# A change to a kernel

A Trainium2 kernel in raw Bass. Each change is traced through the code before it is run; then its result is given, and at the end why.

## The inputs

From the reference program:

~~~python
kernel_name = 'mk_lm_tower_d1_tok_ids768_r4_ff0b1b'
~~~

The reference program's inputs, by name, type and shape:

~~~text
x: int32 [8, 256]
L0_tok_emb: float32 [8000, 192]
L0_tok_Wq: float32 [192, 768]
L0_tok_bq: float32 [768]
L0_tok_Wk: float32 [192, 768]
L0_tok_bk: float32 [768]
L0_tok_Wv: float32 [192, 768]
L0_tok_bv: float32 [768]
L0_tok_Wo: float32 [768, 192]
L0_tok_bo: float32 [192]
L0_tok_W1: float32 [192, 768]
L0_tok_b1: float32 [768]
L0_tok_W2: float32 [768, 192]
L0_tok_b2: float32 [192]
L0_tok_ln1_w: float32 [256, 192]
L0_tok_ln1_b: float32 [256, 192]
L0_tok_ln2_w: float32 [256, 192]
L0_tok_ln2_b: float32 [256, 192]
L0_attn_qkv_w: float32 [576, 192]
L0_attn_qkv_b: float32 [576]
L0_attn_proj_w: float32 [192, 192]
L0_attn_proj_b: float32 [192]
L0_attn_q_norm_w: float32 [16]
L0_attn_k_norm_w: float32 [16]
L0_ffn_gamma_in: float32 [192]
L0_ffn_slots1: float32 [8, 16, 192]
L0_ffn_gamma2: float32 [8, 192]
L0_ffn_w_slot2: float32 [8, 192, 768]
L0_ffn_w1: float32 [8, 4, 192, 1024]
L0_ffn_b1: float32 [8, 4, 1024]
L0_ffn_w2: float32 [8, 4, 512, 192]
L0_ffn_b2: float32 [8, 4, 192]
~~~

## The kernel

This version passes the check below. Parts that the changes do not touch are left out, as marked.

~~~python
from contextlib import ExitStack
import numpy as np
import concourse.bass as bass
from concourse import mybir
ALU = mybir.AluOpType
ACT = mybir.ActivationFunctionType
AX = mybir.AxisListType
F32 = mybir.dt.float32
BF16 = mybir.dt.bfloat16
U32 = mybir.dt.uint32
P = 128
BATCH, SEQ, DIM = 8, 256, 192
HALF = DIM // 2
AUG = HALF + 1
TILES = BATCH * SEQ // P
TPS = SEQ // P
TOK_HID = 768
HC = TOK_HID // P
HEADS, HDIM = 12, 16
QUADS, QH = 3, 4
PARTS = 6
KS = PARTS * HDIM
KM = KS + 2 * QH
SUM = HDIM
GROUP = 64
GPS = SEQ // GROUP
NGROUPS = BATCH * GPS
E1, S1, E2 = 8, 16, 4
MEAN = 4
HID = 512
REST = DIM - P
BUFS = 8
EARLY = 4
ROWS = 4
W = 2
WIDE = 4
STEPS = BATCH // W
ROOT = float(DIM) ** 0.5
# ... lines 39 to 43 left out
ds = bass.ds
# ... lines 45 to 50 left out
class Shared:
    def __init__(self):
        self.t = {}
        self.own, self.before = [], []
# ... lines 55 to 57 left out
        self.before, self.before_scope = self.own, self.own_scope
        self.own, self.own_scope = [], ExitStack()
    def stage_semaphore(self, semaphore):
        s = self.own_scope.enter_context(semaphore)
# ... lines 62 to 66 left out
def fold_weights(nc, g):
    g.next_stage()
    with ExitStack() as ctx:
        sb = lambda name, shape, dt=F32: ctx.enter_context(nc.sbuf_tensor(name, shape, dt))
        sem = lambda name: g.stage_semaphore(nc.semaphore(name))
# ... lines 72 to 74 left out
        w1_t = sb("w1_t", [P, HC, DIM + 1])
        wo = sb("wo", [P, HC, DIM])
        w2 = sb("w2", [P, HC, DIM])
# ... lines 78 to 83 stand in the diff
        slots_rn = sb("slots_rn", [P, 1])
        loaded_qk = sem("loaded_qk")
        loaded_v = sem("loaded_v")
# ... lines 87 to 89 left out
        zeroed = sem("zeroed")
# ... lines 91 to 95 left out
        slots_normed = sem("slots_normed")
# ... lines 97 to 113 left out
        def _(pool):
            pool.dma_start(g.ids[:, :], g.d["ids"]).then_inc(g.ids_loaded, 16)
            nc.gpsimd.memset(g.ident[:, :], 0.0).then_inc(ident_zeroed, 1)
            nc.gpsimd.memset(g.average[:, :], 1.0 / MEAN).then_inc(masks_zeroed, 1)
# ... lines 118 to 141 left out
        def _(act):
# ... lines 143 to 145 left out
            act.dma_start(slots_raw[:, :], g.d["slots1"]).then_inc(loaded_slots, 16)
            nc.scalar.preload_act_table_set(EXP_LN)
            act.wait_ge(loaded_slots, 16)
            nc.scalar.activation(slots_sq[:, :], slots_raw[:, :], ACT.Square,
                                 accum_out=slots_ss[:, :]).then_inc(slots_squared, 1)
# ... lines 151 to 155 left out
            nc.scalar.activation(slots_rn[:, :], slots_ln[:, :], ACT.Exp, scale=-0.5).then_inc(slots_rooted, 1)
        @block.tensor
        def _(pe):
# ... lines 159 to 163 left out
                last.then_inc(folded, 1)
            pe.wait_ge(zeroed, 1)
            pe.wait_ge(row_set, 1)
# ... lines 167 to 177 stand in the diff
                    bank = g.ps[2 + 2 * n + c]
                    for j in range(HC):
                        last = nc.tensor.matmul(bank[0:AUG, 0:DIM], lhs[:, j, c * HALF:c * HALF + AUG],
                                                rhs[:, j, :], start=(j == 0), stop=(c == 0 and j == HC - 1))
                    if c == 1:
                        last = nc.tensor.matmul(bank[0:AUG, 0:DIM], last_row[:, :], tail_bias[:, n, :],
# ... lines 184 to 186 left out
        def _(dve):
# ... lines 188 to 192 left out
            nc.vector.memset(last_row[:, :], 0.0).then_inc(zeroed, 1)
            nc.vector.memset(g.mean_all[:, :], 1.0 / P).then_inc(g.consts_set, 1)
            dve.wait_ge(zeroed, 1)
            nc.vector.memset(last_row[:, HALF:AUG], 1.0).then_inc(row_set, 1)
            for s in range(WIDE):
                nc.vector.memset(g.xt[s][HALF:AUG, :, :], 1.0).then_inc(g.ones_set, 1)
# ... lines 199 to 212 stand in the diff
    with ExitStack() as ctx:
        def sb(name, shape, dt=F32):
            return [ctx.enter_context(nc.sbuf_tensor(f"{name}{s}", shape, dt)) for s in range(WIDE)]
        sem = lambda name: g.stage_semaphore(nc.semaphore(name))
# ... lines 217 to 226 left out
        bn = sb("bn", [P, TPS, 6])
        one = lambda name, shape: ctx.enter_context(nc.sbuf_tensor(name, shape, F32))
# ... lines 229 to 239 left out
        def at(i, s, per=1, n=1):
            return (WIDE * i + s) * per + n
# ... lines 242 to 256 left out
        def _(pool):
# ... lines 258 to 273 left out
            for r in range(2):
                for s in range(2):
                    rows = g.k_t[s][KS:KM, :, :].rearrange("p (q h) n -> p q h n", h=QH)
# ... lines 277 to 292 left out
            def turn(i, ahead):
                for s in range(WIDE):
                    pe.wait_ge(tok["placed"], at(i, s))
                    if ahead:
                        pe.wait_ge(tok["gelued"], WIDE * (i - 1) + s + 1)
                    for c in range(2):
                        for t in range(TPS):
                            last = nc.tensor.transpose(
                                g.ps[2 * s][0:HALF, c * SEQ + t * P:c * SEQ + (t + 1) * P],
                                placed[s][:, t, c * HALF:(c + 1) * HALF], g.ident[:, :])
                    last.then_inc(tok["turned"], 1)
# ... lines 304 to 381 left out
            def root(i, which):
                n = norms(i, which)
                act.wait_ge(tok["var_ready"], n)
                nc.scalar.activation(log_var[:, :], neg_var[:, :], ACT.Ln, bias=g.eps5[:, :], scale=-1.0
                                     ).then_inc(tok["logged"], 1)
                act.wait_ge(tok["logged"], n)
                nc.scalar.activation(rstd[:, :], log_var[:, :], ACT.Exp, scale=-0.5).then_inc(tok["rooted"], 1)
# ... lines 389 to 508 left out
def attention(nc, g):
    g.next_stage()
    QK = 2 * TPS * HEADS
    with ExitStack() as ctx:
        sb = lambda name, shape, dt=F32: ctx.enter_context(nc.sbuf_tensor(name, shape, dt))
        sem = lambda name: g.stage_semaphore(nc.semaphore("att_" + name))
        q_t, k_t, val, ident_b, weight = g.q_t, g.k_t, g.val, g.ident_b, g.qk_weight
        bn = sb("att_bn", [P, TPS, 6])
        mv = sb("att_mv", [P, TPS, 2])
        log_v = sb("att_log", [P, TPS])
# ... lines 519 to 534 left out
        x_t, mixed_t = g.xt[0:2], g.xt[2]
        S = {n: sem(n) for n in (
            "stats", "mean_var", "logged", "rooted", "normed", "x_turned", "x_kept", "qk_made", "v_made",
            "v_kept", "squared", "summed", "rms_logged", "rms_rooted", "scaled", "weighted", "part1",
            "rem1", "part2", "part3", "q_copied", "k_copied", "filled", "fill_kept_v", "fill_kept_s",
            "max_scored", "maxed", "max_hi", "max_rem", "max_lo", "max_turned", "max_kept",
            "scored", "exped", "mixed", "out_kept", "out_turned", "inverted", "divided", "mixed_turned",
# ... lines 542 to 842 left out
        def _(dve):
# ... lines 844 to 941 left out
            def keep_max(n, s, q):
                count = QUADS * n + q
# ... lines 944 to 957 left out
            def add(n):
# ... lines 959 to 963 left out
            def body(n, s, first=False, stat=True, make=True, fill=True):
# ... lines 965 to 1001 left out
        def _(pool):
            def weigh(n):
                for t in range(TPS):
                    pool.wait_ge(S["scaled"], 2 * n + t + 1)
                    q_part = qk[:, 2 * t * HEADS:(2 * t + 1) * HEADS, :]
                    nc.gpsimd.tensor_tensor(q_part, q_part,
                                            weight[:, :].unsqueeze(1).broadcast_to((P, HEADS, HDIM)), ALU.mult
                                            ).then_inc(S["weighted"], 1)
# ... lines 1010 to 1012 left out
            def body(n, s, first=False, stat=True, make=True, fill=True):
                if make:
                    weigh(n + 2)
            schedule(pool, prologue, body, lambda n, s: None)
# ... lines 1017 to 1267 stand in the diff
                load_slot2(sp, g, 0, s)
            for n in range(EARLY):
                load_expert(sp, g, n)
# ... lines 1271 to 1279 stand in the diff
def load_expert(sp, g, n):
    b = n % BUFS
    sp.dma_start(g.w1[b][:, :], g.d["w1"][n // E2, n % E2]).then_inc(g.w1_loaded[b], 16)
    sp.dma_start(g.w2[b][:, :, :], g.d["w2e"][n // E2, n % E2]).then_inc(g.w2_loaded[b], 16)
def second_slots(nc, g):
    g.next_stage()
    with ExitStack() as ctx:
        def sb(name, shape, dt=F32):
            return [ctx.enter_context(nc.sbuf_tensor(f"ss_{name}{s}", shape, dt)) for s in range(W)]
        sem = lambda name: g.stage_semaphore(nc.semaphore("ss_" + name))
        mean_k = sb("mean_k", [HALF, 2, P])
        square = sb("square", [P, DIM])
        ss = sb("ss", [P, E2])
        log_s = sb("log_s", [P, E2])
        factor = sb("factor", [P, E2])
        se = sb("se", [P, E2, DIM])
        weight, loaded = g.w_slot2, g.w_slot2_loaded
        S = {n: [sem(f"{n}{s}") for s in range(W)] for n in (
            "means", "made", "squared", "logged", "rooted", "normed", "turned", "kept_v", "kept_s")}
# ... lines 1299 to 1321 left out
        def _(pe):
# ... lines 1323 to 1332 left out
            def turn(i, s):
                pe.wait_ge(S["normed"][s], i + 1)
                pe.wait_ge(S["kept_v"][s], i)
                pe.wait_ge(S["kept_s"][s], i)
                for c in range(2):
                    for e in range(E2):
                        last = nc.tensor.transpose(g.ps[4 * s + 2 + c][0:HALF, e * P:(e + 1) * P],
                                                   se[s][:, e, c * HALF:(c + 1) * HALF], g.ident[:, :])
                last.then_inc(S["turned"][s], 1)
# ... lines 1342 to 1348 left out
        def _(act):
            def root(i, s):
                act.wait_ge(S["made"][s], i + 1)
                for e in range(E2):
                    act.wait_ge(S["squared"][s], E2 * i + e)
                    nc.scalar.activation(square[s][:, :],
                                         g.ps[4 * s + e // 2][:, (e % 2) * DIM:(e % 2 + 1) * DIM], ACT.Square,
                                         accum_out=ss[s][:, e:e + 1]).then_inc(S["squared"][s], 1)
                act.wait_ge(S["squared"][s], E2 * (i + 1))
                nc.scalar.activation(log_s[s][:, :], ss[s][:, :], ACT.Ln, scale=1.0 / DIM,
                                     bias=g.eps_dim[:, :]).then_inc(S["logged"][s], 1)
                act.wait_ge(S["logged"][s], i + 1)
                nc.scalar.activation(factor[s][:, :], log_s[s][:, :], ACT.Exp, scale=-0.5
                                     ).then_inc(S["rooted"][s], 1)
            def keep(i, s):
                act.wait_ge(S["turned"][s], i + 1)
                nc.scalar.nop(nofuse=True)
                nc.scalar.copy(dest(i, s, 1), source(s, 1)).then_inc(S["kept_s"][s], 1)
# ... lines 1367 to 1376 left out
            def keep(i, s):
                dve.wait_ge(S["turned"][s], i + 1)
                nc.vector.nop(nofuse=True)
                nc.vector.tensor_copy(dest(i, s, 0), source(s, 0)).then_inc(S["kept_v"][s], 1)
# ... lines 1381 to 1387 left out
def second_dispatch(nc, g):
    g.next_stage()
    with ExitStack() as ctx:
        def sb(name, shape, dt=F32):
            return [ctx.enter_context(nc.sbuf_tensor(f"sd_{name}{s}", shape, dt)) for s in range(W)]
        sem = lambda name: g.stage_semaphore(nc.semaphore("sd_" + name))
        yn = sb("yn", [P, GPS, DIM])
        yn_t = [w[:, :, 0:GPS * P] for w in g.w_slot2]
        logits = sb("logits", [P, GPS, P])
# ... lines 1397 to 1402 left out
        comb = sb("comb", [P, GPS, P])
        disp_t = sb("disp_t", [P, GPS, P])
        disp = sb("disp", [P, GPS, P])
        S = {n: sem(n) for n in (
            "yn_turned", "yn_kept_s", "yn_kept_v", "logits_made", "masked", "row_maxed",
            "row_exped", "row_inverted", "combined", "logits_turned", "col_maxed", "col_exped",
            "col_inverted", "dispatched", "disp_turned", "disp_kept", "weights_made", "weights_kept",
            "inputs_kept_s", "inputs_kept_v")}
        fetched = [sem(f"fetched{s}") for s in range(W)]
        inputs_made = [sem(f"inputs_made{s}") for s in range(W)]
        at = lambda i, s, per=1: (W * i + s + 1) * per
# ... lines 1414 to 1568 left out
        def sb(name, shape, dt=F32):
            return [ctx.enter_context(nc.sbuf_tensor(f"ex_{name}{u}", shape, dt)) for u in range(2)]
# ... lines 1571 to 1573 left out
        rows = [ctx.enter_context(nc.sbuf_tensor(f"ex_rows{u}", [P, DIM], F32)) for u in range(ROWS)]
        g.w1 += [ctx.enter_context(nc.sbuf_tensor(f"w1_{b}", [P, 3 * HID], F32)) for b in range(EARLY, BUFS)]
        g.w2 += [ctx.enter_context(nc.sbuf_tensor(f"w2_{b}", [P, HID // P, DIM], F32)) for b in range(EARLY, BUFS)]
        S = {n: sem(n) for n in ("hidden", "gelued", "acted", "made", "kept")}
# ... lines 1578 to 1653 left out
            def keep(n):
                dve.wait_ge(S["made"], n + 1)
                if n >= ROWS:
                    dve.wait_ge(written[n % ROWS], 16 * (n // ROWS))
                nc.vector.tensor_copy(rows[n % ROWS][:, :], out_bank(n)[:, 0:DIM]).then_inc(S["kept"], 1)
# ... lines 1659 to 1667 left out
def combine(nc, g):
    g.next_stage()
    with ExitStack() as ctx:
        def sb(name, shape, dt=F32):
            return [ctx.enter_context(nc.sbuf_tensor(f"co_{name}{s}", shape, dt)) for s in range(WIDE)]
        sem = lambda name: g.stage_semaphore(nc.semaphore("co_" + name))
        rows = sb("rows", [P, GPS, DIM])
        mix = sb("mix", [P, SEQ])
        final = sb("final", [P, TPS, DIM])
        S = {n: sem(n) for n in ("biased_even", "biased_odd", "fetched", "added")}
        mixed = [sem(f"mixed{s}") for s in range(WIDE)]
        stored = [sem(f"stored{s}") for s in range(WIDE)]
        at = lambda i, s: WIDE * i + s + 1
# ... lines 1681 to 1725 left out
        def _(sp):
            g.clear_before(sp)
            with sp.Fori(0, BATCH // WIDE) as i:
                for s in range(WIDE):
                    sp.wait_ge(S["added"], at(i, s))
                    sp.dma_start(g.out[:, ds((WIDE * i + s) * TPS, TPS), :], final[s][:, :, :]
                                 ).then_inc(stored[s], 16)
            for s in range(WIDE):
                sp.wait_ge(stored[s], 16 * BATCH // WIDE)
def tower(nc, d, out):
    g = Shared()
    g.d, g.out = d, out
    with ExitStack() as ctx:
        sb = lambda name, shape, dt=F32: ctx.enter_context(nc.sbuf_tensor(name, shape, dt))
        sem = lambda name: ctx.enter_context(nc.semaphore(name))
        g.psum = ctx.enter_context(nc.psum_tensor("banks", [P, 8, 512], F32))
        g.ps = [g.psum[:, n, :] for n in range(8)]
        g.h = sb("h", [P, TILES, DIM])
        g.ident = sb("ident", [P, P])
        g.average = sb("average", [P, P // MEAN])
# ... lines 1746 to 1752 stand in the diff
        g.w2_loaded = [sem(f"w2_loaded{b}") for b in range(BUFS)]
        g.scratch = nc.dram_tensor("rows_scratch", (E1, E2, P, DIM), F32, kind="Internal").ap()
        g.ids_loaded, g.gathered, g.operands_loaded = sem("ids_loaded"), sem("gathered"), sem("operands_loaded")
        g.ident_made, g.masks_made, g.consts_set = sem("ident_made"), sem("masks_made"), sem("consts_set")
        g.folds_ready, g.ones_set = sem("folds_ready"), sem("ones_set")
        def operands(scope, names):
            for n in names:
                g.t[n] = scope.enter_context(nc.sbuf_tensor(n + "_sb", list(d[n].shape), F32))[
# ... lines 1761 to 1781 left out
        g.yn = sb("yn_all", [P, NGROUPS, DIM])
        g.w_slot2 = [sb(f"w_slot2_{s}", [HALF, 2, E2 * DIM]) for s in range(W)]
        g.w_slot2_loaded = [sem(f"w_slot2_loaded{s}") for s in range(W)]
        g.comb_t = sb("comb_t", [P, BATCH * SEQ])
        g.means_t = sb("means_t", [HALF, 2, E1, NGROUPS, MEAN])
# ... lines 1787 to 1845 left out
~~~

## The check

Each version is built for the chip and then run in the instruction-level simulator with its race detector on. The run must end, and the outputs must be finite and agree with the reference within bounds. A version can fail by a data race, a semaphore race, a deadlock, NaN or inf, wrong values, a read of memory that it has not written, or a refusal by the build. The simulator fills memory that was never written with NaN and refuses most reads of bytes that still belong to an earlier tile.

## Change 1, to the kernel above

~~~diff
--- before.py
+++ after.py
@@ -78,6 +78,7 @@
         tail_bias = sb("tail_bias", [1, 2, DIM])
         last_row = sb("last_row", [1, AUG])
         slots_raw = sb("slots_raw", [P, DIM])
+        slots_two = sb("slots_two", [P, 2 * DIM])
         slots_sq = sb("slots_sq", [P, DIM])
         slots_ss = sb("slots_ss", [P, 1])
         slots_ln = sb("slots_ln", [P, 1])
@@ -167,11 +168,11 @@
             pe.wait_ge(loaded_bias, 16)
             for n, (lhs, rhs, loaded) in enumerate(((wv_t, wo, loaded_v), (w1_t, w2, loaded_1))):
                 if n == 1:
-                    pe.wait_ge(slots_normed, 1)
+                    pe.wait_ge(slots_normed, 2)
                     pe.wait_ge(g.ident_made, 1)
-                    for c in range(2):
-                        last = nc.tensor.transpose(g.ps[6][0:HALF, c * P:(c + 1) * P],
-                                                   slots_raw[:, c * HALF:(c + 1) * HALF], g.ident[:, :])
+                    for c in range(3):
+                        last = nc.tensor.transpose(g.ps[6][:, c * P:(c + 1) * P],
+                                                   slots_two[:, c * P:(c + 1) * P], g.ident[:, :])
                     last.then_inc(slots_turned, 1)
                 pe.wait_ge(loaded, 32)
                 for c in range(2):
@@ -199,14 +200,15 @@
             for n, fold in enumerate((g.qk_fold, g.vo_fold, g.mlp_fold)):
                 if n == 1:
                     dve.wait_ge(slots_rooted, 1)
-                    nc.vector.tensor_scalar(slots_raw[:, :], slots_raw[:, :], slots_rn[:, :], ROOT, ALU.mult,
-                                            ALU.mult).then_inc(slots_normed, 1)
+                    for c in range(2):
+                        nc.vector.tensor_scalar(slots_two[:, c * DIM:(c + 1) * DIM], slots_raw[:, :], slots_rn[:, :],
+                                                ROOT, ALU.mult, ALU.mult).then_inc(slots_normed, 1)
                 for c in range(2):
                     dve.wait_ge(folded, 2 * n + c + 1)
                     nc.vector.tensor_copy(fold[:, c, :], g.ps[2 * n + c][0:AUG, 0:fold.shape[2]]
                                           ).then_inc(g.folds_ready, 1)
             dve.wait_ge(slots_turned, 1)
-            nc.vector.tensor_copy(g.phi_t[:, :, :], g.ps[6][0:HALF, 0:2 * P].rearrange("p (c n) -> p c n", c=2)
+            nc.vector.tensor_copy(g.phi_t[:, :, :], g.ps[6][:, 0:3 * P].rearrange("p (c n) -> p c n", c=3)
                                   ).then_inc(g.folds_ready, 1)
 def token_mixer(nc, g):
     g.next_stage()
@@ -1017,251 +1019,268 @@
 def first_slots(nc, g):
     g.next_stage()
     with ExitStack() as ctx:
-        def sb(name, shape, dt=F32):
-            return [ctx.enter_context(nc.sbuf_tensor(f"fs_{name}{s}", shape, dt)) for s in range(WIDE)]
+        def sb(name, shape, count):
+            return [ctx.enter_context(nc.sbuf_tensor(f"fs_{name}{s}", shape, F32)) for s in range(count)]
         sem = lambda name: g.stage_semaphore(nc.semaphore("fs_" + name))
-        bn = sb("bn", [P, TPS, 6])
         one = lambda name, shape: ctx.enter_context(nc.sbuf_tensor("fs_" + name, shape, F32))
-        mv = one("mv", [P, WIDE * TPS, 2])
-        log_v = one("log_v", [P, WIDE * TPS])
-        factor = one("factor", [P, WIDE * TPS])
-        centred = sb("centred", [P, TPS, DIM])
-        x = sb("x", [P, TPS, DIM])
-        x_t = sb("x_t", [HALF, 2, SEQ])
-        neg_slot = sb("neg_slot", [P, GPS])
-        neg_tok = sb("neg_tok", [P, TPS])
-        disp_t = sb("disp_t", [P, SEQ])
-        disp_sum = sb("disp_sum", [P, GPS])
-        comb = sb("comb", [P, TPS, P])
-        comb_sum = sb("comb_sum", [P, TPS])
-        comb_inv = sb("comb_inv", [P, TPS])
-        disp = sb("disp", [P, GPS, P])
-        square = sb("square", [P, DIM])
-        slot_ss = sb("slot_ss", [P, GPS])
-        eps_part = sb("eps_part", [P, GPS])
-        slot_var = sb("slot_var", [P, GPS])
-        slot_log = sb("slot_log", [P, GPS])
-        slot_fac = sb("slot_fac", [P, GPS])
-        yn = sb("yn", [P, GPS, DIM])
-        mean_rows = sb("mean_rows", [P, DIM])
+        NX, NC = 4, 3
+        bn = one("bn", [P, BATCH, TPS, 6])
+        mv = one("mv", [P, BATCH * TPS, 2])
+        log_v = one("log_v", [P, BATCH * TPS])
+        factor = one("factor", [P, BATCH * TPS])
+        centred = sb("centred", [P, TPS, DIM], 2)
+        x = sb("x", [P, TPS * (DIM + 1)], NX)
+        x_t = sb("x_t", [P, 3, P], 2)
+        neg_slot = one("neg_slot", [P, BATCH, GPS])
+        neg_tok = one("neg_tok", [P, BATCH, TPS])
+        disp_t = sb("disp_t", [P, SEQ], 2)
+        comb = sb("comb", [P, TPS, P], NC)
+        comb_sum = one("comb_sum", [P, BATCH, TPS])
+        comb_inv = one("comb_inv", [P, BATCH, TPS])
+        disp = sb("disp", [P, TPS, P], 2)
+        square = one("square", [P, GPS, DIM])
+        slot_sum = one("slot_sum", [P, BATCH, GPS])
+        slot_ss = one("slot_ss", [P, BATCH, GPS])
+        eps_part = one("eps_part", [P, BATCH, GPS])
+        slot_var = one("slot_var", [P, BATCH, GPS])
+        slot_log = one("slot_log", [P, BATCH, GPS])
+        slot_fac = one("slot_fac", [P, BATCH, GPS])
+        mean_rows = sb("mean_rows", [P, DIM], 2)
         S = {n: sem(n) for n in (
-            "stats", "mean_var", "logged", "rooted", "centred", "weighted", "turned", "kept", "logits",
+            "ones_set", "stats", "mean_var", "logged", "rooted", "centred", "weighted", "turned", "kept", "logits",
             "slot_maxed", "tok_maxed", "disp_exped", "comb_exped", "inverted", "combined", "disp_turned",
-            "comb_turned", "disp_kept", "comb_kept", "slots_made", "squared", "eps_made", "var_made",
-            "slot_logged", "slot_rooted", "slots_normed", "stored", "means_made", "mean_rows_kept",
-            "means_turned", "means_kept", "zeroed")}
-        at = lambda i, s, per=1: (WIDE * i + s + 1) * per
+            "comb_turned", "disp_kept", "comb_kept", "slots_made", "squared", "sums_kept", "eps_made", "var_made",
+            "slot_logged", "slot_rooted", "slots_normed", "means_made", "mean_rows_kept",
+            "means_turned", "means_kept")}
+        MEANS, BY_SLOT, BY_TOKEN, TURN = 0, 1, 2, 3
+        SLOTS = lambda n: (4 + 2 * (n % 2), 5 + 2 * (n % 2))
+        FEATS = lambda t: slice(1 + t * DIM, 1 + (t + 1) * DIM)
+        AND_ONE = lambda t: slice(t * (DIM + 1), (t + 1) * (DIM + 1))
+        def slots_of(n, gr):
+            t = gr // 2
+            first = t * (DIM + 1) + 1 - t
+            return g.ps[SLOTS(n)[gr % 2]][:, first:first + DIM]
+        def chunks(t):
+            return ((slice(0, P), 2 * t), (slice(0, REST) if t == 0 else slice(REST, P), 1))
         block = ctx.enter_context(nc.Block())
         @block.tensor
         def _(pe):
-            pe.wait_ge(S["zeroed"], 2 * WIDE)
-            with pe.Fori(0, BATCH // WIDE) as i:
-                for s in range(WIDE):
-                    pe.wait_ge(S["weighted"], at(i, s))
-                    for c in range(2):
-                        for t in range(TPS):
-                            last = nc.tensor.transpose(
-                                g.ps[2 * s][0:HALF, c * SEQ + t * P:c * SEQ + (t + 1) * P],
-                                x[s][:, t, c * HALF:(c + 1) * HALF], g.ident[:, :])
-                    last.then_inc(S["turned"], 1)
-                for s in range(WIDE):
-                    pe.wait_ge(S["kept"], at(i, s))
-                    bank = g.ps[2 * s + 1]
-                    for c in range(2):
-                        nc.tensor.matmul(bank[:, 0:SEQ], g.phi_t[:, c, :], x_t[s][0:HALF, c, :],
-                                         start=(c == 0), stop=(c == 1))
-                    for t in range(TPS):
-                        for c in range(2):
-                            last = nc.tensor.matmul(bank[:, SEQ + t * P:SEQ + (t + 1) * P],
-                                                    x_t[s][0:HALF, c, t * P:(t + 1) * P], g.phi_t[:, c, :],
-                                                    start=(c == 0), stop=(c == 1))
-                    last.then_inc(S["logits"], 1)
-                for s in range(WIDE):
-                    pe.wait_ge(S["disp_exped"], at(i, s, GPS))
-                    for t in range(TPS):
-                        last = nc.tensor.transpose(g.ps[2 * s][:, t * P:(t + 1) * P],
-                                                   disp_t[s][:, t * P:(t + 1) * P], g.ident[:, :])
-                    last.then_inc(S["disp_turned"], 1)
-                for s in range(WIDE):
-                    pe.wait_ge(S["combined"], at(i, s))
-                    for t in range(TPS):
-                        last = nc.tensor.transpose(g.ps[2 * s + 1][:, t * P:(t + 1) * P], comb[s][:, t, :],
-                                                   g.ident[:, :])
-                    last.then_inc(S["comb_turned"], 1)
-                for s in range(WIDE):
-                    pe.wait_ge(S["disp_kept"], at(i, s, 2))
-                    pe.wait_ge(S["comb_kept"], at(i, s))
-                    for gr in range(GPS):
-                        t = gr // 2
-                        last = nc.tensor.matmul(g.ps[2 * s + gr % 2][:, t * DIM:(t + 1) * DIM],
-                                                disp[s][:, gr, :], x[s][:, t, :], start=True, stop=True)
-                    last.then_inc(S["slots_made"], 1)
-                for s in range(WIDE):
-                    pe.wait_ge(S["slots_normed"], at(i, s, GPS))
-                    for gr in range(GPS):
-                        m0 = gr * (P // MEAN)
-                        last = nc.tensor.matmul(g.ps[2 * s + 1][m0:m0 + P // MEAN, 0:DIM], g.average[:, :],
-                                                yn[s][:, gr, :], start=True, stop=True)
-                    last.then_inc(S["means_made"], 1)
-                for s in range(WIDE):
-                    pe.wait_ge(S["mean_rows_kept"], at(i, s))
-                    for c in range(2):
-                        last = nc.tensor.transpose(g.ps[2 * s][0:HALF, c * P:(c + 1) * P],
-                                                   mean_rows[s][:, c * HALF:(c + 1) * HALF], g.ident[:, :])
-                    last.then_inc(S["means_turned"], 1)
+            def turn(n):
+                pe.wait_ge(S["weighted"], n + 1)
+                if n >= 2:
+                    pe.wait_ge(S["disp_kept"], n - 1)
+                for c in range(3):
+                    last = nc.tensor.transpose(g.ps[TURN][:, c * P:(c + 1) * P],
+                                               x[n % NX][:, 1 + c * P:1 + (c + 1) * P], g.ident[:, :])
+                last.then_inc(S["turned"], 1)
+            def logits(n):
+                pe.wait_ge(S["kept"], n + 1)
+                pe.wait_ge(S["disp_exped"], GPS * n)
+                pe.wait_ge(S["comb_exped"], TPS * n)
+                for t in range(TPS):
+                    for part in range(2):
+                        for to_slots in (True, False):
+                            of = t if to_slots else 1 - t
+                            rows, c = chunks(of)[part]
+                            of_x, of_phi = x_t[n % 2][rows, c, :], g.phi_t[rows, c, :]
+                            bank, lhs, rhs = (BY_SLOT, of_phi, of_x) if to_slots else (BY_TOKEN, of_x, of_phi)
+                            last = nc.tensor.matmul(g.ps[bank][:, of * P:(of + 1) * P], lhs, rhs,
+                                                    start=(part == 0 and t == 0), stop=(part == 1),
+                                                    skip_group_check=True)
+                last.then_inc(S["logits"], 1)
+            def turn_comb(n):
+                pe.wait_ge(S["combined"], n + 1)
+                pe.wait_ge(S["kept"], min(n + 3, BATCH))
+                for t in range(TPS):
+                    last = nc.tensor.transpose(g.ps[TURN][:, t * P:(t + 1) * P], comb[n % NC][:, t, :], g.ident[:, :])
+                last.then_inc(S["comb_turned"], 1)
+            def turn_disp(n):
+                pe.wait_ge(S["disp_exped"], GPS * (n + 1))
+                pe.wait_ge(S["kept"], min(n + 2, BATCH))
+                pe.wait_ge(S["comb_kept"], n)
+                for t in range(TPS):
+                    last = nc.tensor.transpose(g.ps[TURN][:, t * P:(t + 1) * P],
+                                               disp_t[n % 2][:, t * P:(t + 1) * P], g.ident[:, :])
+                last.then_inc(S["disp_turned"], 1)
+            def make_slots(n):
+                pe.wait_ge(S["disp_kept"], n + 1)
+                pe.wait_ge(S["slots_normed"], GPS * (n - 1) if n else 0)
+                for t in range(TPS):
+                    for half in range(2):
+                        rows = slice(GROUP * half, GROUP * (half + 1))
+                        last = nc.tensor.matmul(g.ps[SLOTS(n)[half]][:, AND_ONE(t)], disp[n % 2][rows, t, :],
+                                                x[n % NX][rows, AND_ONE(t)], start=True, stop=True)
+                last.then_inc(S["slots_made"], 1)
+            def make_means(n):
+                pe.wait_ge(S["slots_normed"], GPS * (n + 1))
+                pe.wait_ge(S["means_kept"], 2 * n)
+                for gr in range(GPS):
+                    m0 = gr * (P // MEAN)
+                    last = nc.tensor.matmul(g.ps[MEANS][m0:m0 + P // MEAN, 0:DIM], g.average[:, :],
+                                            g.yn[:, n * GPS + gr, :], start=True, stop=True)
+                last.then_inc(S["means_made"], 1)
+            def turn_means(n):
+                pe.wait_ge(S["mean_rows_kept"], n + 1)
+                for c in range(2):
+                    last = nc.tensor.transpose(g.ps[MEANS][0:HALF, 2 * P + c * P:2 * P + (c + 1) * P],
+                                               mean_rows[n % 2][:, c * HALF:(c + 1) * HALF], g.ident[:, :])
+                last.then_inc(S["means_turned"], 1)
+            pe.wait_ge(S["ones_set"], 2 * NX)
+            turn(0)
+            for n in range(BATCH + 4):
+                if n < BATCH:
+                    logits(n)
+                if 0 <= n - 2 < BATCH:
+                    turn_comb(n - 2)
+                if 0 <= n - 3 < BATCH:
+                    turn_means(n - 3)
+                if 0 <= n - 1 < BATCH:
+                    turn_disp(n - 1)
+                if n + 1 < BATCH:
+                    turn(n + 1)
+                if 0 <= n - 1 < BATCH:
+                    make_slots(n - 1)
+                if 0 <= n - 2 < BATCH:
+                    make_means(n - 2)
         @block.scalar
         def _(act):
             act.wait_ge(g.consts_set, 2)
-            def root(i):
-                act.wait_ge(S["mean_var"], at(i, WIDE - 1, TPS))
-                nc.scalar.activation(log_v[:, :], mv[:, :, 1], ACT.Ln, scale=1.0 + 1e-6 / DIM,
+            def root(pair):
+                cols = slice(2 * pair * TPS, 2 * (pair + 1) * TPS)
+                act.wait_ge(S["mean_var"], 2 * (pair + 1) * TPS)
+                nc.scalar.activation(log_v[:, cols], mv[:, cols, 1], ACT.Ln, scale=1.0 + 1e-6 / DIM,
                                      bias=g.eps_norms[:, :]).then_inc(S["logged"], 1)
-                act.wait_ge(S["logged"], i + 1)
-                nc.scalar.activation(factor[:, :], log_v[:, :], ACT.Exp, scale=-0.5).then_inc(S["rooted"], 1)
-            def body(i, more):
-                for s in range(WIDE):
-                    act.wait_ge(S["turned"], at(i, s))
-                    nc.scalar.copy(x_t[s][0:HALF, :, :], g.ps[2 * s][0:HALF, :].rearrange("p (c n) -> p c n", c=2)
-                                   ).then_inc(S["kept"], 1)
-                for s in range(WIDE):
-                    act.wait_ge(S["slot_maxed"], at(i, s))
-                    act.wait_ge(S["tok_maxed"], at(i, s))
-                    for gr in range(GPS):
-                        cols = slice(gr * GROUP, (gr + 1) * GROUP)
-                        nc.scalar.activation(disp_t[s][:, cols], g.ps[2 * s + 1][:, cols], ACT.Exp,
-                                             bias=neg_slot[s][:, gr:gr + 1], accum_out=disp_sum[s][:, gr:gr + 1]
-                                             ).then_inc(S["disp_exped"], 1)
-                    for t in range(TPS):
-                        nc.scalar.activation(comb[s][:, t, :], g.ps[2 * s + 1][:, SEQ + t * P:SEQ + (t + 1) * P],
-                                             ACT.Exp, bias=neg_tok[s][:, t:t + 1],
-                                             accum_out=comb_sum[s][:, t:t + 1]).then_inc(S["comb_exped"], 1)
-                if more:
-                    root(i + 1)
-                for s in range(WIDE):
-                    act.wait_ge(S["disp_turned"], at(i, s))
-                    for half in range(2):
-                        rows = slice(GROUP * half, GROUP * (half + 1))
-                        nc.scalar.copy(disp[s][rows, half::2, :],
-                                       g.ps[2 * s][rows, 0:SEQ].rearrange("p (t n) -> p t n", t=TPS)
-                                       ).then_inc(S["disp_kept"], 1)
-                def root_slots(s):
-                    act.wait_ge(S["var_made"], at(i, s))
-                    nc.scalar.activation(slot_log[s][:, :], slot_var[s][:, :], ACT.Ln, scale=1.0 / DIM
-                                         ).then_inc(S["slot_logged"], 1)
-                    act.wait_ge(S["slot_logged"], at(i, s))
-                    nc.scalar.activation(slot_fac[s][:, :], slot_log[s][:, :], ACT.Exp, scale=-0.5
-                                         ).then_inc(S["slot_rooted"], 1)
-                for s in range(WIDE):
-                    act.wait_ge(S["slots_made"], at(i, s))
-                    for gr in range(GPS):
-                        t = gr // 2
-                        act.wait_ge(S["squared"], at(i, s, GPS) - GPS + gr)
-                        nc.scalar.activation(square[s][:, :],
-                                             g.ps[2 * s + gr % 2][:, t * DIM:(t + 1) * DIM], ACT.Square,
-                                             accum_out=slot_ss[s][:, gr:gr + 1]).then_inc(S["squared"], 1)
-                    if s:
-                        root_slots(s - 1)
-                root_slots(WIDE - 1)
-                for s in range(WIDE):
-                    act.wait_ge(S["means_made"], at(i, s))
-                    nc.scalar.copy(mean_rows[s][:, :], g.ps[2 * s + 1][:, 0:DIM]).then_inc(S["mean_rows_kept"], 1)
-                for s in range(WIDE):
-                    nc.scalar.nop(nofuse=True)
-                    nc.scalar.copy(g.yn[:, ds((WIDE * i + s) * GPS, GPS), :], yn[s][:, :, :]
-                                   ).then_inc(S["stored"], 1)
+                act.wait_ge(S["logged"], pair + 1)
+                nc.scalar.activation(factor[:, cols], log_v[:, cols], ACT.Exp, scale=-0.5).then_inc(S["rooted"], 1)
+            def keep(n):
+                act.wait_ge(S["turned"], n + 1)
+                if n >= 2:
+                    act.wait_ge(S["logits"], n - 1)
+                nc.scalar.copy(x_t[n % 2][:, :, :], g.ps[TURN][:, 0:3 * P].rearrange("p (c n) -> p c n", c=3)
+                               ).then_inc(S["kept"], 1)
+            def disp_exp(n):
+                act.wait_ge(S["slot_maxed"], n + 1)
+                if n >= 2:
+                    act.wait_ge(S["disp_turned"], n - 1)
+                for gr in range(GPS):
+                    cols = slice(gr * GROUP, (gr + 1) * GROUP)
+                    nc.scalar.activation(disp_t[n % 2][:, cols], g.ps[BY_SLOT][:, cols], ACT.Exp,
+                                         bias=neg_slot[:, n, gr:gr + 1]).then_inc(S["disp_exped"], 1)
+            def comb_exp(n):
+                act.wait_ge(S["tok_maxed"], n + 1)
+                if n >= NC:
+                    act.wait_ge(S["comb_turned"], n - NC + 1)
+                for t in range(TPS):
+                    nc.scalar.activation(comb[n % NC][:, t, :], g.ps[BY_TOKEN][:, t * P:(t + 1) * P], ACT.Exp,
+                                         bias=neg_tok[:, n, t:t + 1], accum_out=comb_sum[:, n, t:t + 1]
+                                         ).then_inc(S["comb_exped"], 1)
+            def squares(n):
+                act.wait_ge(S["slots_made"], n + 1)
+                act.wait_ge(S["squared"], GPS * n)
+                for gr in range(GPS):
+                    nc.scalar.activation(square[:, gr, :], slots_of(n, gr), ACT.Square,
+                                         accum_out=slot_ss[:, n, gr:gr + 1]).then_inc(S["squared"], 1)
+            def root_slots(n):
+                act.wait_ge(S["var_made"], n + 1)
+                nc.scalar.activation(slot_log[:, n, :], slot_var[:, n, :], ACT.Ln, scale=1.0 / DIM
+                                     ).then_inc(S["slot_logged"], 1)
+                act.wait_ge(S["slot_logged"], n + 1)
+                nc.scalar.activation(slot_fac[:, n, :], slot_log[:, n, :], ACT.Exp, scale=-0.5
+                                     ).then_inc(S["slot_rooted"], 1)
+            def keep_mean_rows(n):
+                act.wait_ge(S["means_made"], n + 1)
+                if n >= 2:
+                    act.wait_ge(S["means_turned"], n - 1)
+                nc.scalar.copy(mean_rows[n % 2][:, :], g.ps[MEANS][:, 0:DIM]).then_inc(S["mean_rows_kept"], 1)
             root(0)
-            with act.Fori(0, BATCH // WIDE - 1) as i:
-                body(i, more=True)
-            body(BATCH // WIDE - 1, more=False)
+            keep(0)
+            root(1)
+            for n in range(BATCH + 4):
+                if 0 <= n - 3 < BATCH:
+                    keep_mean_rows(n - 3)
+                if 0 <= n - 2 < BATCH:
+                    squares(n - 2)
+                    root_slots(n - 2)
+                if n < BATCH:
+                    disp_exp(n)
+                if n + 1 < BATCH:
+                    keep(n + 1)
+                if n < BATCH:
+                    comb_exp(n)
+                if n in (1, 3):
+                    root(2 + n // 2)
         @block.vector
         def _(dve):
-            def row_stats(i):
-                dve.wait_ge(S["rooted"], i)
-                for s in range(WIDE):
-                    for t in range(TPS):
-                        nc.vector.nop(nofuse=True)
-                        row = g.h[:, ds(TPS * (WIDE * i + s) + t, 1), :].rearrange("p a n -> p (a n)")
-                        nc.vector.bn_stats(bn[s][:, t, :], row).then_inc(S["stats"], 1)
-                dve.wait_ge(S["centred"], WIDE * TPS * i)
-                for s in range(WIDE):
-                    dve.wait_ge(S["stats"], at(i, s, TPS))
-                    nc.vector.nop(nofuse=True)
-                    for t in range(TPS):
-                        nc.vector.bn_aggr(mv[:, s * TPS + t, :], bn[s][:, t, :]).then_inc(S["mean_var"], 1)
-            def centre(i):
-                dve.wait_ge(S["rooted"], i + 1)
-                dve.wait_ge(S["weighted"], WIDE * i)
-                for s in range(WIDE):
-                    for t in range(TPS):
-                        row = g.h[:, ds(TPS * (WIDE * i + s) + t, 1), :].rearrange("p a n -> p (a n)")
-                        col = s * TPS + t
-                        nc.vector.tensor_scalar(centred[s][:, t, :], row, mv[:, col, 0:1], factor[:, col:col + 1],
-                                                ALU.subtract, ALU.mult).then_inc(S["centred"], 1)
-            def body(i, more):
-                dve.wait_ge(S["slots_made"], WIDE * i)
-                dve.wait_ge(S["centred"], at(i, WIDE - 1, TPS))
-                for s in range(WIDE):
-                    nc.vector.tensor_tensor(x[s][:, :, :], centred[s][:, :, :],
-                                            g.t["gamma_in"].unsqueeze(1).broadcast_to((P, TPS, DIM)), ALU.mult
-                                            ).then_inc(S["weighted"], 1)
-                for s in range(WIDE):
-                    dve.wait_ge(S["logits"], at(i, s))
-                    nc.vector.tensor_reduce(neg_slot[s][:, :],
-                                            g.ps[2 * s + 1][:, 0:SEQ].rearrange("p (g n) -> p g n", g=GPS),
-                                            AX.X, ALU.max, negate=True).then_inc(S["slot_maxed"], 1)
-                    nc.vector.tensor_reduce(neg_tok[s][:, :],
-                                            g.ps[2 * s + 1][:, SEQ:].rearrange("p (t n) -> p t n", t=TPS),
-                                            AX.X, ALU.max, negate=True).then_inc(S["tok_maxed"], 1)
-                if more:
-                    row_stats(i + 1)
-                for s in range(WIDE):
-                    dve.wait_ge(S["comb_exped"], at(i, s, TPS))
-                    nc.vector.reciprocal(comb_inv[s][:, :], comb_sum[s][:, :]).then_inc(S["inverted"], 1)
-                    dve.wait_ge(S["inverted"], at(i, s))
-                    nc.vector.tensor_tensor(comb[s][:, :, :], comb[s][:, :, :],
-                                            comb_inv[s][:, :].unsqueeze(2).broadcast_to((P, TPS, P)), ALU.mult
-                                            ).then_inc(S["combined"], 1)
-                for s in range(WIDE):
-                    dve.wait_ge(S["comb_turned"], at(i, s))
-                    nc.vector.nop(nofuse=True)
-                    nc.vector.tensor_copy(g.comb_t[:, ds((WIDE * i + s) * SEQ, SEQ)], g.ps[2 * s + 1][:, 0:SEQ]
-                                          ).then_inc(S["comb_kept"], 1)
-                if more:
-                    centre(i + 1)
-                def norm_slots(s):
-                    dve.wait_ge(S["slot_rooted"], at(i, s))
-                    for gr in range(GPS):
-                        t = gr // 2
-                        nc.vector.scalar_tensor_tensor(
-                            out=yn[s][:, gr, :], in0=g.ps[2 * s + gr % 2][:, t * DIM:(t + 1) * DIM],
-                            scalar=slot_fac[s][:, gr:gr + 1], in1=g.t["gamma2"], op0=ALU.mult, op1=ALU.mult
-                            ).then_inc(S["slots_normed"], 1)
-                dve.wait_ge(S["stored"], WIDE * i)
-                for s in range(WIDE):
-                    nc.vector.scalar_tensor_tensor(out=eps_part[s][:, :], in0=disp_sum[s][:, :], scalar=1e-6,
-                                                   in1=disp_sum[s][:, :], op0=ALU.mult, op1=ALU.mult
-                                                   ).then_inc(S["eps_made"], 1)
-                for s in range(WIDE):
-                    dve.wait_ge(S["eps_made"], at(i, s))
-                    dve.wait_ge(S["squared"], at(i, s, GPS))
-                    nc.vector.tensor_tensor(slot_var[s][:, :], slot_ss[s][:, :], eps_part[s][:, :], ALU.add
-                                            ).then_inc(S["var_made"], 1)
-                    if s:
-                        norm_slots(s - 1)
-                norm_slots(WIDE - 1)
-                for s in range(WIDE):
-                    dve.wait_ge(S["means_turned"], at(i, s))
-                    nc.vector.nop(nofuse=True)
-                    for c in range(2):
-                        nc.vector.tensor_copy(
-                            g.means_t[:, c, :, ds((WIDE * i + s) * GPS, GPS), :],
-                            g.ps[2 * s][0:HALF, c * P:(c + 1) * P].rearrange("p (g k m) -> p k g m", g=GPS, k=E1)
-                            ).then_inc(S["means_kept"], 1)
-            row_stats(0)
-            centre(0)
-            with dve.Fori(0, BATCH // WIDE - 1) as i:
-                body(i, more=True)
-            body(BATCH // WIDE - 1, more=False)
+            def row_stats(n):
+                for t in range(TPS):
+                    nc.vector.bn_stats(bn[:, n, t, :], g.h[:, TPS * n + t, :]).then_inc(S["stats"], 1)
+                dve.wait_ge(S["stats"], TPS * (n + 1))
+                for t in range(TPS):
+                    nc.vector.bn_aggr(mv[:, n * TPS + t, :], bn[:, n, t, :]).then_inc(S["mean_var"], 1)
+            def maxima(n):
+                dve.wait_ge(S["logits"], n + 1)
+                nc.vector.tensor_reduce(neg_slot[:, n, :], g.ps[BY_SLOT][:, 0:SEQ].rearrange("p (g n) -> p g n", g=GPS),
+                                        AX.X, ALU.max, negate=True).then_inc(S["slot_maxed"], 1)
+                nc.vector.tensor_reduce(neg_tok[:, n, :], g.ps[BY_TOKEN][:, 0:SEQ].rearrange("p (t n) -> p t n", t=TPS),
+                                        AX.X, ALU.max, negate=True).then_inc(S["tok_maxed"], 1)
+            def invert(n):
+                dve.wait_ge(S["comb_exped"], TPS * (n + 1))
+                nc.vector.reciprocal(comb_inv[:, n, :], comb_sum[:, n, :]).then_inc(S["inverted"], 1)
+            def keep_comb(n):
+                dve.wait_ge(S["comb_turned"], n + 1)
+                nc.vector.tensor_copy(g.comb_t[:, n * SEQ:(n + 1) * SEQ], g.ps[TURN][:, 0:SEQ]
+                                      ).then_inc(S["comb_kept"], 1)
+            def keep_disp(n):
+                dve.wait_ge(S["disp_turned"], n + 1)
+                if n >= 2:
+                    dve.wait_ge(S["slots_made"], n - 1)
+                nc.vector.tensor_copy(disp[n % 2][:, :, :], g.ps[TURN][:, 0:SEQ].rearrange("p (t n) -> p t n", t=TPS)
+                                      ).then_inc(S["disp_kept"], 1)
+            def slot_variance(n):
+                dve.wait_ge(S["squared"], GPS * (n + 1))
+                for t in range(TPS):
+                    col = 0 if t == 0 else 2 * (DIM + 1) - 1
+                    a = SLOTS(n)[0]
+                    nc.vector.tensor_copy(slot_sum[:, n, 2 * t:2 * t + 2], g.psum[:, a:a + 2, col]
+                                          ).then_inc(S["sums_kept"], 1)
+                dve.wait_ge(S["sums_kept"], 2 * (n + 1))
+                nc.vector.scalar_tensor_tensor(out=eps_part[:, n, :], in0=slot_sum[:, n, :], scalar=1e-6,
+                                               in1=slot_sum[:, n, :], op0=ALU.mult, op1=ALU.mult
+                                               ).then_inc(S["eps_made"], 1)
+                dve.wait_ge(S["eps_made"], n + 1)
+                nc.vector.tensor_tensor(slot_var[:, n, :], slot_ss[:, n, :], eps_part[:, n, :], ALU.add
+                                        ).then_inc(S["var_made"], 1)
+            def norm_slots(n):
+                dve.wait_ge(S["slot_rooted"], n + 1)
+                for gr in range(GPS):
+                    nc.vector.scalar_tensor_tensor(
+                        out=g.yn[:, n * GPS + gr, :], in0=slots_of(n, gr), scalar=slot_fac[:, n, gr:gr + 1],
+                        in1=g.t["gamma2"], op0=ALU.mult, op1=ALU.mult).then_inc(S["slots_normed"], 1)
+            def keep_means(n):
+                dve.wait_ge(S["means_turned"], n + 1)
+                for c in range(2):
+                    nc.vector.tensor_copy(
+                        g.means_t[:, c, :, n * GPS:(n + 1) * GPS, :],
+                        g.ps[MEANS][0:HALF, 2 * P + c * P:2 * P + (c + 1) * P].rearrange(
+                            "p (g k m) -> p k g m", g=GPS, k=E1)).then_inc(S["means_kept"], 1)
+            for n in range(4):
+                row_stats(n)
+            for n in range(BATCH + 4):
+                if n < BATCH:
+                    maxima(n)
+                if 0 <= n - 2 < BATCH:
+                    slot_variance(n - 2)
+                    keep_comb(n - 2)
+                if 0 <= n - 1 < BATCH:
+                    keep_disp(n - 1)
+                if 0 <= n - 2 < BATCH:
+                    norm_slots(n - 2)
+                if 0 <= n - 3 < BATCH:
+                    keep_means(n - 3)
+                if n + 4 < BATCH:
+                    row_stats(n + 4)
+                if n < BATCH:
+                    invert(n)
         @block.sync
         def _(sp):
             for s in range(W):
@@ -1271,9 +1290,36 @@
             g.clear_before(sp)
         @block.gpsimd
         def _(pool):
-            for s in range(WIDE):
-                nc.gpsimd.memset(disp[s][0:GROUP, 1::2, :], 0.0).then_inc(S["zeroed"], 1)
-                nc.gpsimd.memset(disp[s][GROUP:P, 0::2, :], 0.0).then_inc(S["zeroed"], 1)
+            def make_x(n):
+                pool.wait_ge(S["rooted"], n // 2 + 1)
+                if n >= 2:
+                    pool.wait_ge(S["weighted"], n - 1)
+                for t in range(TPS):
+                    col = n * TPS + t
+                    nc.gpsimd.tensor_scalar(centred[n % 2][:, t, :], g.h[:, col, :], mv[:, col, 0:1],
+                                            factor[:, col:col + 1], ALU.subtract, ALU.mult
+                                            ).then_inc(S["centred"], 1)
+                pool.wait_ge(S["centred"], TPS * (n + 1))
+                if n >= NX:
+                    pool.wait_ge(S["slots_made"], n - NX + 1)
+                nc.gpsimd.tensor_tensor(x[n % NX][:, 1:1 + TPS * DIM].rearrange("p (t d) -> p t d", t=TPS),
+                                        centred[n % 2][:, :, :],
+                                        g.t["gamma_in"].unsqueeze(1).broadcast_to((P, TPS, DIM)), ALU.mult
+                                        ).then_inc(S["weighted"], 1)
+            def scale_comb(n):
+                pool.wait_ge(S["inverted"], n + 1)
+                nc.gpsimd.tensor_tensor(comb[n % NC][:, :, :], comb[n % NC][:, :, :],
+                                        comb_inv[:, n, :].unsqueeze(2).broadcast_to((P, TPS, P)), ALU.mult
+                                        ).then_inc(S["combined"], 1)
+            for s in range(NX):
+                for col in (0, TPS * (DIM + 1) - 1):
+                    nc.gpsimd.memset(x[s][:, col:col + 1], 1.0).then_inc(S["ones_set"], 1)
+            for n in range(3):
+                make_x(n)
+            for n in range(BATCH):
+                scale_comb(n)
+                if n + 3 < BATCH:
+                    make_x(n + 3)
 def load_slot2(sp, g, i, s):
     sp.dma_start(g.w_slot2[s][:, :, :], g.d["w_slot2"][ds(W * i + s, 1)].rearrange("a p c n -> (a p) c n")
                  ).then_inc(g.w_slot2_loaded[s], 16)
@@ -1746,7 +1792,7 @@
         g.block_mask = sb("block_mask", [P, P])
         g.eps5, g.eps6, g.rms_eps, g.eps_norms, g.eps_dim = (
             sb(name, [P, 1]) for name in ("eps5", "eps6", "rms_eps", "eps_norms", "eps_dim"))
-        g.phi_t = sb("phi_t", [HALF, 2, P])
+        g.phi_t = sb("phi_t", [P, 3, P])
         g.w1 = [sb(f"w1_{b}", [P, 3 * HID]) for b in range(EARLY)]
         g.w2 = [sb(f"w2_{b}", [P, HID // P, DIM]) for b in range(EARLY)]
         g.w1_loaded = [sem(f"w1_loaded{b}") for b in range(BUFS)]
~~~

### Trace

1. Hunks in order.
- fold_weights buffers: adds `slots_two` [128, 384].
- fold_weights PE: `slots_normed` wait goes from 1 to 2; three transposes from `slots_two` into bank 6, columns 0:384, 128 partitions.
- fold_weights DVE: two scaled copies into `slots_two`; `g.phi_t` copy becomes [128, 3, 128].
- first_slots: buffers renamed and resized, loops unrolled to python `range`, new banks (0 MEANS, 1 BY_SLOT, 2 BY_TOKEN, 3 TURN, 4 to 7 SLOTS), Pool now makes `x` and scales `comb`, DVE writes `g.yn` directly.
- Pool: `zeroed` memsets go; `ones_set` memsets of `x` columns 0 and 385 arrive.
- tower: `phi_t` becomes [P, 3, P].

2. fold_weights. DVE at n=1 increments `slots_normed` twice before its `folded` waits, so the PE wait of 2 is met. Columns 0:384 of `slots_two` are all written (0:192 and 192:384). Bank 6 is outside the fold banks 0 to 5. Three 128-column transposes fill 384 columns, and the copy reads exactly those. `folds_ready` still gets seven increments. Closed.

3. Layout. `x` has a one at 0, tile 0 features at 1:193, tile 1 features at 193:385, and a one at 385. Transpose chunk 0 is tile 0 features 0:128; chunk 1 holds tile 0 features 128:192 in rows 0:64 and tile 1 features 0:64 in rows 64:128; chunk 2 is tile 1 features 64:192. `chunks(0)` gives (0:128, c=0), (0:64, c=1); `chunks(1)` gives (0:128, c=2), (64:128, c=1). `phi_t` has the same doubled layout, so the contracted features agree.

4. Accumulation flags in `logits`: `start=(part == 0 and t == 0)`. In bank 1 the first matmul writes columns 0:128 and clears the whole bank's bits; part 1 adds. At t=1 part 0 lacks start, but columns 128:256 have clear bits, so it overwrites, and part 1 adds. Bank 2 does the same with `of = 1 - t`, columns 128:256 first. The Trainium skill's PSUM page states that start clears bits over the whole bank and that a later group on disjoint columns may omit it. The result is right.

5. Could two row tiles write one bank together? At t=0 part 1, rows 0:64 go to bank 1 and rows 64:128 to bank 2; at t=1 part 1, rows 64:128 go to bank 1 and rows 0:64 to bank 2, with full-height matmuls between. In `make_slots`, half 0 always uses the even SLOTS bank and half 1 the odd one. The TensorE page of the Trainium skill has matmuls start and finish in order, and the half-height neighbours target different banks. Closed.

6. `make_slots` reads. Each start=True clears only bits, so tile 0's columns 0:193 survive tile 1's write at 193:386. `slots_of` starts at 1 for t=0 and 193+1-1=193 for t=1, the feature columns. The sums sit in columns 0 and 385, as `col` says; `g.psum[:, a:a + 2, col]` reads half 0 and half 1, groups 2t and 2t+1. These equal the old `disp_sum`. One PSUM input only, so legal on DVE. Each half contracts its own 64 rows, so the zeroed half-blocks are no longer needed.

7. Bank 3. PE trip m issues turn_comb(m-2), turn_disp(m-1), turn(m+1). For m=4: turn_comb(2) waits `kept` ≥ 5, so turn(4) is read. turn_disp(3) waits `comb_kept` ≥ 3, so comb 2 is read. turn(5) waits `disp_kept` ≥ 4, so disp 3 is read. First trip: turn(1) follows logits(0), which waited `kept` 1. At m=1, turn(2) waits `disp_kept` 1. Last trips: turn_disp(7) at m=8 is followed by make_slots(7), waiting `disp_kept` 8, before turn_comb(7) at m=9. Closed.

8. Banks 1 and 2: logits(n) waits `disp_exped` 4n and `comb_exped` 2n. disp_exp waits `slot_maxed`, comb_exp waits `tok_maxed`; ACT may read bank 1 while DVE reduces bank 2, which are different banks. Banks 4 to 7: make_slots(n) waits `slots_normed` 4(n-1), so batch n-2 is finished. Squares, the sum copy and the norm are chained by `squared`, `var_made` and `slot_rooted`. Bank 0: make_means(n) waits `means_kept` 2n; turn_means waits `mean_rows_kept`; its columns 256:512 miss 0:192. No two engines meet in a bank.

9. Ring reuse. `x` (4): make_x(n) waits `slots_made` n-3, covering batch n-4 and its earlier transpose. `x_t` (2): keep waits `logits` n-1. `disp_t`: `disp_turned` n-1. `comb` (3): `comb_turned` n-2. `disp`: `slots_made` n-1. `mean_rows`: `means_turned` n-1. `centred`: `weighted` n-1. Each covers the previous occupant. `bn`, `mv` and the sums have a column per batch, so no reuse.

10. Is there a cycle? Trip m=3. PE logits(3) needs keep(3) and comb_exp(2), both ACT trip 2. DVE maxima(3) follows. ACT keep_mean_rows(0) needs make_means(0), PE trip 2; squares(1) needs make_slots(1), PE trip 2. root_slots(1) needs slot_variance(1), DVE trip 3 after maxima. PE turn_comb(1) needs scale_comb(1), from invert(1). turn_means(0) needs keep_mean_rows(0). turn_disp(2) needs keep_comb(1), reached on DVE before keep_disp(2). turn(4) needs make_x(4), after scale_comb(1), plus keep_disp(2). ACT disp_exp(3), keep(4), comb_exp(3), then DVE invert(3). make_means(1) needs norm_slots(1) and keep_means(0), both reachable. No cycle.

11. Statistics. root(0) and root(1) need `mean_var` 4 and 8, from row_stats(0..3) before the loop. root(2) at ACT trip 1 needs 12: row_stats(4) and (5), DVE trips 0 and 1. root(3) at trip 3 needs 16: rows 6 and 7, trips 2 and 3. make_x(4) needs `rooted` 3 and make_x(6) needs 4; both come earlier than their PE uses at trips 3 and 5. In the tail, turn_means(7) and keep_means(7) run at trip 10, inside range 12.

12. Legality on Pool: all `make_x` and `scale_comb` operands are SBUF fp32, and none is PSUM. Its dependent `centred` read waits for `centred`. Cores read only their own partitions. `ones_set` reaches 8 = 2·NX before turn(0). `g.h` and `gamma_in` come from earlier stages; whether Pool is ordered after them rests on the stage boundary, whose lines are left out. Each sem has one incrementing engine. The first_slots buffers shrink; `phi_t` grows 512 bytes and the fold stage 1536 more. That total cannot be formed.

13. The riskiest new access is bank 3, shared by three transposes and two readers; `pe.wait_ge(S["disp_kept"], n - 1)` with the `kept` and `comb_kept` waits closes it. Nothing was found that fails. The residue is unseen SBUF space and stage ordering for Pool. The forecast is a pass.

Verdict before the run: it passes the check (chance of passing: 88 in 100).

### Result

The version failed with a data race.

~~~text
PsumBankConflict: PSUM bank conflict (core 0): PE WRITE(banks) and the earlier PE WRITE(banks) both use PSUM bank 1, partitions 0-31, and nothing orders them: the earlier instruction is PE instruction #1523 and engine PE is only synchronized with PE instructions through #1520. PSUM collision: two Tensor Engine matmuls from different row tiles (stationary operands at SBUF partitions 0 and 64, tiling mode 64x128) write the same PSUM bank quadrant (partitions 0-127 and 0-127) without ordering. The PE array runs different row tiles of one tiling mode concurrently; on trn2 this is NRT error 1004 (PSUM_COLLISION) at 4 or more fp32 columns per matmul and silently wrong sums at 1-2 columns.
Prior Instruction I-3662 :  PE Matmult out=[dt.float32@banks_set+512:[[4096, 128], [1, 128]]] in=[dt.float32@fs_x_t0_set+128:[[384, 64], [1, 128]], dt.float32@phi_t_set+128:[[384, 64], [1, 128]]] start_tensor_calc=False stop_tensor_calc=True tile_size=(64, 128) tile_position=(0, 0) 
Current Instruction I-3666 :  PE Matmult out=[dt.float32@banks_set+640:[[4096, 128], [1, 128]]] in=[dt.float32@fs_x_t0_set+24704:[[384, 64], [1, 128]], dt.float32@phi_t_set+24704:[[384, 64], [1, 128]]] start_tensor_calc=False stop_tensor_calc=True tile_size=(64, 128) tile_position=(64, 0) 
~~~

## Trying a fix

The message names two unordered PE writes to bank 1. In `logits(0)`, #1523 (I-3662) is the `t=0`, `part=1` matmul from rows 0:64 into columns 0:128. I-3666, four instructions later, is the `t=1`, `part=1` matmul from rows 64:128 into columns 128:256. Bank 2 has the mirrored pair. The change's `chunks` and the `g.ps[bank]` matmuls set this off; the full-height pair between them does not count as ordering for the detector, against step 5. In-order finish does not keep row tiles apart. A repair can supply completion of both first half-height matmuls before the second pair. A counted wait does that for both banks; splitting the banks by tile would also alter every reader. `make_slots` keeps each row half in its own bank, and the next `logits` waits for this one's readers.

~~~diff
--- before.py
+++ after.py
@@ -1049,4 +1049,5 @@
         S = {n: sem(n) for n in (
             "ones_set", "stats", "mean_var", "logged", "rooted", "centred", "weighted", "turned", "kept", "logits",
+            "halves_added",
             "slot_maxed", "tok_maxed", "disp_exped", "comb_exped", "inverted", "combined", "disp_turned",
             "comb_turned", "disp_kept", "comb_kept", "slots_made", "squared", "sums_kept", "eps_made", "var_made",
@@ -1080,4 +1081,6 @@
                 for t in range(TPS):
                     for part in range(2):
+                        if t == 1 and part == 1:
+                            pe.wait_ge(S["halves_added"], 2 * (n + 1))
                         for to_slots in (True, False):
                             of = t if to_slots else 1 - t
@@ -1088,4 +1091,6 @@
                                                     start=(part == 0 and t == 0), stop=(part == 1),
                                                     skip_group_check=True)
+                            if t == 0 and part == 1:
+                                last.then_inc(S["halves_added"], 1)
                 last.then_inc(S["logits"], 1)
             def turn_comb(n):
~~~

Each `logits(n)` adds two increments, one per bank, so `2 * (n + 1)` needs both before either second half-height matmul. The increments precede the wait on PE, so no cycle arises, and later increments follow it. Accumulation flags and operands stay the same. The stage holds 33 named semaphores instead of 32, which likely fits. The main remaining risk is a later fault that this early stop hid, in bank sharing or Pool ordering. Chance of passing: 85 in 100.

The patched version passed the check.

The run confirms that the two increments and the wait for `2 * (n + 1)` order the row tiles, and no second fault appeared; it was not run on a chip. The patch cures the fault and keeps the change's layout. It gives up queueing the second half-height pair behind the first without a wait. The bank 2 increment was not tested alone. Giving each token tile's logits their own bank, in `logits` and its readers, would also keep the row tiles apart.

## Why change 1 failed

The deciding rule is in the message and on the Trainium skill's PSUM page: different row tiles may not access one PSUM bank at the same time, and software has to keep them apart. Disjoint columns do not help. Before the change `x_t[s][0:HALF, c, :]` kept every logits matmul in one row tile.

For writes that overlap in time the page reports collisions measured on trn2. Whether these would overlap on a chip was not tried.

The trace in hindsight. Step 5 asked the right question and listed the right pairs, then closed on "matmuls start and finish in order, and the half-height neighbours target different banks". In-order start and finish does not exclude overlap: the TensorE page shows matmuls of different row groups running concurrently, starting about 4 ns apart. Step 5 compared only adjacent half-height matmuls and took the full-height ones as a separator. A list of row tiles per bank between waits would have shown both tiles in banks 1 and 2.

Step 8's "No two engines meet in a bank" holds, but it does not cover the case in which one engine meets itself. Step 13 named bank 3 as the riskiest new access, and its search found nothing that fails. The flag reasoning of step 4 holds: the patched version keeps those flags and passed. The banks that the trace did close in step 5 for `make_slots` needed no wait, since each row half keeps its own bank there.

To carry over. When matmuls read their operands from different row tiles, such as pieces of a contraction that start at SBUF partitions 0 and 64, list the row tiles of each tiling mode that write each PSUM bank between waits or drains, and do not count queue order or intervening full-height matmuls as ordering between different row tiles of one tiling mode.
